# Recommendation model forward: embedding lookups, pairwise dot products, three-layer top network

A Trainium2 kernel in raw Bass, and a series of changes to it. Each change is traced through the code, then its result is given.

The batch of 512 is handled as four tiles of 128, and PE, ACT and DVE walk the same static list `STEPS`. Ten tables of 1000 rows are looked up by one-hot matmuls into `acc`, with each table split into `th` and `tl`. The other 16 are gathered by Pool into the `xg` ring, four features to a chunk, transposed by PE into `flip` and copied by ACT into `xT`. The `gram` steps form the pairwise products, which DVE rearranges into `z`, and `fold`, `top1`, `top2` and `top3` run the top network with weights that SP loads in pieces. Counting semaphores order everything between queues, each attached to the instruction or transfer whose completion it signals.

## The inputs

The reference program's inputs, by name, type and shape:

~~~text
r_dense_features: float32 [512, 128]
ids: int32 [512, 26]
tbl_0: float32 [1250, 128]
tbl_1: float32 [125000, 128]
tbl_2: float32 [12500, 128]
tbl_3: float32 [1000, 128]
tbl_4: float32 [12500, 128]
tbl_5: float32 [12500, 128]
tbl_6: float32 [1000, 128]
tbl_7: float32 [1250, 128]
tbl_8: float32 [1000, 128]
tbl_9: float32 [1250, 128]
tbl_10: float32 [12500, 128]
tbl_11: float32 [1250, 128]
tbl_12: float32 [12500, 128]
tbl_13: float32 [1000, 128]
tbl_14: float32 [12500, 128]
tbl_15: float32 [12500, 128]
tbl_16: float32 [1000, 128]
tbl_17: float32 [12500, 128]
tbl_18: float32 [12500, 128]
tbl_19: float32 [1000, 128]
tbl_20: float32 [1000, 128]
tbl_21: float32 [1000, 128]
tbl_22: float32 [1000, 128]
tbl_23: float32 [1000, 128]
tbl_24: float32 [1000, 128]
tbl_25: float32 [1000, 128]
W_top1: float32 [607, 512]
b_top1: float32 [512]
W_top2: float32 [512, 256]
b_top2: float32 [256]
W_top3: float32 [256, 1]
~~~

## The kernel

This version passes the check below.

~~~python
import numpy as np
import concourse.bass as bass
from concourse import mybir
from contextlib import ExitStack
F32 = mybir.dt.float32
F32R = mybir.dt.float32r
I32 = mybir.dt.int32
ALU = mybir.AluOpType
ACT = mybir.ActivationFunctionType
B, D, NT = 512, 128, 26
ROWS = [1250, 125000, 12500, 1000, 12500, 12500, 1000, 1250, 1000, 1250, 12500, 1250, 12500, 1000,
        12500, 12500, 1000, 12500, 12500, 1000, 1000, 1000, 1000, 1000, 1000, 1000]
N_ONEHOT = 10
SMALL = [f for f in range(NT) if ROWS[f] == 1000]
ONEHOT = SMALL[len(SMALL) - N_ONEHOT:]
GATHERED = [f for f in range(NT) if f not in ONEHOT]
NG = len(GATHERED)
F = NT + 1
SLOTS = [0] + [f + 1 for f in GATHERED + ONEHOT]
TILES = B // 128
CHUNK = 4
CHUNKS = [(c, min(c + CHUNK, NG + 1)) for c in range(1, NG + 1, CHUNK)]
NC_T = len(CHUNKS)
R = 8
GRP = 32
HALF = GRP // 2
PAD = 5
NPAIR = F // 2
ZROWS = F + NPAIR
ZI = 9
ZC = F // ZI
ZK = ZI * NPAIR
H1, H2 = 512, 256
N1, N2 = H1 // 128, H2 // 128
COST = {"onehot": 39, "chunk": 5, "gram": 20, "dense": 10, "fold": 5, "top1": 30, "top2": 18, "top3": 5}
GATHER_COST, FIRST_GATHER, START = 12.5, 50, 57
def schedule():
    steps, now = [], START
    def add(*step):
        nonlocal now
        steps.append(step)
        now += COST[step[0]]
    def next_chunk():
        return sum(s[0] == "chunk" for s in steps)
    def gathered(q):
        tile, c = divmod(q, NC_T)
        return FIRST_GATHER + 22 + GATHER_COST * (tile * NG + CHUNKS[c][1] - 1)
    def add_chunk(tile):
        q = next_chunk()
        if q < NC_T * min(tile + 1, TILES) and gathered(q) <= now:
            add("chunk", q)
    for i in range(N_ONEHOT):
        add("onehot", i)
        add_chunk(1)
    for t in range(TILES):
        rest = [(s, t - 1) for s in ("fold", "top1", "top2", "top3")] if t else []
        while (q := next_chunk()) < NC_T * (t + 1):
            if gathered(q) <= now or not rest:
                now = max(now, gathered(q))
                add("chunk", q)
            else:
                add(*rest.pop(0))
        for step in rest:
            add(*step)
        for h in range(2):
            add("gram", t, h)
            add_chunk(t + 1)
        add("dense", t)
        add_chunk(t + 1)
    for s in ("fold", "top1", "top2", "top3"):
        add(s, TILES - 1)
    return steps
STEPS = schedule()
FLIPS = {step: n + 1 for n, step in enumerate(x for x in STEPS if x[0] == "chunk")}
XG_RING = 10
OH_RING = 16
TAB_RING = 3
WARM_UP = 8
def build(nc, tables, onehot_tables, gather_ids, onehot_ids, dense, w1z, w1d, w2, w3, b1, b2, out):
    with ExitStack() as ctx:
        def sb(name, shape, dt=F32):
            return ctx.enter_context(nc.sbuf_tensor(name, shape, dt))
        def bank(name):
            return ctx.enter_context(nc.psum_tensor(name, [128, 512], F32))
        def sem(name):
            return ctx.enter_context(nc.semaphore(name))
        xT = sb("xT", [128, TILES, 128 * F + PAD])
        tab = sb("tab", [128, TAB_RING, R, D])
        tab_ids = sb("tab_ids", [128, TAB_RING, B], I32)
        th = sb("th", [128, 2, R, D], F32R)
        tl = sb("tl", [128, 2, R, D], F32R)
        oh = sb("oh", [128, OH_RING, B], F32R)
        xg = sb("xg", [128, XG_RING, CHUNK, D])
        dnT = sb("dnT", [D, B])
        gids = sb("gids", [128, TILES * NG], I32)
        gram_sb = sb("gram_sb", [128, F, GRP])
        zfull = sb("zfull", [128, ZROWS, GRP])
        z = sb("z", [128, ZC * ZK])
        zT = sb("zT", [ZK, ZC, 128])
        w1z_sb = sb("w1z_sb", [ZK, ZC, H1])
        w1d_sb = sb("w1d_sb", [128, 2, H1])
        w2_sb = sb("w2_sb", [128, N1, H2])
        small = sb("small", [128, N2 + N1 + N2])
        w3_sb, b1_sb, b2_sb = small[:, 0:N2], small[:, N2:N2 + N1], small[:, N2 + N1:]
        h1 = sb("h1", [128, N1, 128])
        h2 = sb("h2", [128, N2, 128])
        ident = sb("ident", [128, 128])
        rowno = sb("rowno", [128, R])
        rowneg = sb("rowneg", [128, 1])
        y = sb("y", [1, B])
        acc = [bank(f"acc{i}") for i in range(2)]
        flip = [bank(f"flip{i}") for i in range(2)]
        prod = [bank(f"prod{i}") for i in range(2)]
        fold, last = bank("fold"), bank("last")
        gids_in, dense_in, w1d_in, w1z_in, w2_in, small_in = map(sem, ("gids_in", "dense_in", "w1d_in", "w1z_in", "w2_in", "small_in"))
        first_in, first_ids_in = [sem(f"first_in{i}") for i in range(2)], sem("first_ids_in")
        tab_in = [sem(f"tab_in{i}") for i in range(TAB_RING)]
        xg_in = [sem(f"xg_in{i}") for i in range(XG_RING)]
        ident_zero, ident_ready, rowno_ready = sem("ident_zero"), sem("ident_ready"), sem("rowno_ready")
        rowneg_ready = sem("rowneg_ready")
        th_ready, tl_ready = sem("th_ready"), sem("tl_ready")
        oh_dve, oh_act, distance = sem("oh_dve"), sem("oh_act"), sem("distance")
        oh_used, oh_out = sem("oh_used"), sem("oh_out")
        flipped, flip_out = sem("flipped"), sem("flip_out")
        prod_done, prod_out_act, prod_out_dve = sem("prod_done"), sem("prod_out_act"), sem("prod_out_dve")
        pad_ready, turned, z_ready, folded, zT_ready = sem("pad_ready"), sem("turned"), sem("z_ready"), sem("folded"), sem("zT_ready")
        wd_ready, dense_ready = sem("wd_ready"), sem("dense_ready")
        top1_done, h1_act, h1_dve = sem("top1_done"), sem("h1_act"), sem("h1_dve")
        top2_done, h2_act, h2_dve = sem("top2_done"), sem("h2_act"), sem("h2_dve")
        top3_done, y_ready, y_out = sem("top3_done"), sem("y_ready"), sem("y_out")
        def tab_count(i):
            return 32 * (i // TAB_RING + (i % TAB_RING > 0))
        def gathers_through(q):
            return sum(CHUNKS[k % NC_T][1] - CHUNKS[k % NC_T][0] for k in range(q % XG_RING, q + 1, XG_RING))
        def features(t):
            return xT[:, t, 0:128 * F].rearrange("p (b f) -> p b f", f=F)
        def products_out(copy, h):
            return copy(gram_sb[:, :, HALF * h:HALF * h + HALF],
                        prod[h][:, 0:HALF * F].rearrange("p (j f) -> p f j", f=F))
        block = ctx.enter_context(nc.Block())
        @block.sync
        def _(sp):
            def load_table(i):
                if i >= TAB_RING:
                    sp.wait_ge(tl_ready, i - TAB_RING + 4)
                    sp.wait_ge(oh_dve, (R - 1) * (i - TAB_RING + 1))
                    sp.wait_ge(oh_act, i - TAB_RING + 1)
                sp.dma_start(tab_ids[:, i % TAB_RING, :],
                             onehot_ids[i:i + 1, :].to_broadcast((128, B))).then_inc(tab_in[i % TAB_RING], 16)
                sp.dma_start(tab[:, i % TAB_RING, :, :], onehot_tables[i]).then_inc(tab_in[i % TAB_RING], 16)
            sp.dma_start(gids[:, :], gather_ids).then_inc(gids_in, 16)
            for half in range(2):
                rows = slice(R // 2 * half, R // 2 * (half + 1))
                sp.dma_start(tab[:, 0, rows, :], onehot_tables[0][:, rows, :]).then_inc(first_in[half], 16)
            load_table(1)
            sp.dma_start(dnT[:, :], dense).then_inc(dense_in, 16)
            load_table(2)
            for i in range(TAB_RING, N_ONEHOT):
                load_table(i)
            sp.dma_start(w3_sb, w3).then_inc(small_in, 16)
            sp.dma_start(b1_sb, b1).then_inc(small_in, 16)
            sp.dma_start(b2_sb, b2).then_inc(small_in, 16)
            pieces = [(w1d_sb[:, :, 128 * n:128 * n + 128], w1d[:, :, 128 * n:128 * n + 128], w1d_in) for n in range(N1)]
            pieces += [(w1z_sb[:, c, 256 * n:256 * n + 256], w1z[:, c, 256 * n:256 * n + 256], w1z_in)
                       for c in range(ZC) for n in range(2)]
            pieces += [(w2_sb[:, n, :], w2[:, n, :], w2_in) for n in range(N1)]
            for k, (to, piece, landed) in enumerate(pieces):
                if k:
                    sp.wait_ge(pieces[k - 1][2], 16 * sum(p[2] is pieces[k - 1][2] for p in pieces[:k]))
                sp.dma_start(to, piece).then_inc(landed, 16)
            sp.wait_ge(y_ready, TILES)
            sp.dma_start(out, y[:, :]).then_inc(y_out, 16)
            sp.wait_ge(y_out, 16)
        @block.gpsimd
        def _(pool):
            nc.gpsimd.iota(rowno[:, :], [[1, R]], base=0, channel_multiplier=R,
                           allow_small_or_imprecise_dtypes=True).then_inc(rowno_ready, 1)
            nc.gpsimd.memset(ident[:, :], 0.0).then_inc(ident_zero, 1)
            pool.wait_ge(ident_zero, 1)
            nc.gpsimd.affine_select(out=ident[:, :], in_=ident[:, :], compare_op=ALU.not_equal, fill=1.0, base=0,
                                    pattern=[[-1, 128]], channel_multiplier=1).then_inc(ident_ready, 1)
            pool.wait_ge(gids_in, 16)
            for q in range(TILES * NC_T):
                t, (lo, hi) = q // NC_T, CHUNKS[q % NC_T]
                if q >= XG_RING:
                    pool.wait_ge(flipped, FLIPS["chunk", q - XG_RING])
                for s in range(lo, hi):
                    n = t * NG + s - 1
                    pool.indirect_dma_start(xg[:, q % XG_RING, s - lo, :], None, tables[s - 1],
                                            bass.IndirectOffsetOnAxis(ap=gids[:, n:n + 1], axis=0)
                                            ).then_inc(xg_in[q % XG_RING], 16)
        @block.scalar
        def _(act):
            def table_hi(i):
                if i:
                    act.wait_ge(tab_in[i % TAB_RING], tab_count(i))
                if i >= 2:
                    act.wait_ge(oh_used, R * (i - 1))
                for r in range(0, R, R if i else R // 4):
                    part = slice(r, r + (R if i else R // 4))
                    if i == 0:
                        act.wait_ge(first_in[r // (R // 2)], 16)
                    nc.scalar.copy(th[:, i % 2, part, :], tab[:, i % TAB_RING, part, :]).then_inc(th_ready, 1)
            def last_onehot(i):
                n = R * i + R - 1
                if n >= OH_RING:
                    act.wait_ge(oh_used, n - OH_RING + 1)
                nc.scalar.activation(oh[:, n % OH_RING, :], tab_ids[:, i % TAB_RING, :], ACT.Abs,
                                     bias=rowneg[:, :]).then_inc(distance, 1)
                act.wait_ge(distance, i + 1)
                nc.scalar.activation(oh[:, n % OH_RING, :], oh[:, n % OH_RING, :].bitcast(F32), ACT.Relu,
                                     bias=1.0, scale=-1.0).then_inc(oh_act, 1)
            act.dma_start(tab_ids[:, 0, :], onehot_ids[0:1, :].to_broadcast((128, B))).then_inc(first_ids_in, 16)
            act.wait_ge(rowno_ready, 1)
            nc.scalar.mul(rowneg[:, :], rowno[:, R - 1:R], -1.0).then_inc(rowneg_ready, 1)
            table_hi(0)
            act.wait_ge(rowneg_ready, 1)
            act.wait_ge(first_ids_in, 16)
            last_onehot(0)
            for step in STEPS:
                kind, t = step[0], step[1]
                if kind == "onehot":
                    if t + 1 < N_ONEHOT:
                        table_hi(t + 1)
                        last_onehot(t + 1)
                    act.wait_ge(oh_used, R * (t + 1))
                    nc.scalar.copy(xT[:, :, 0:128 * F].rearrange("p t (b f) -> p t b f", f=F)[:, :, :, NG + 1 + t],
                                   acc[t % 2][:, :].rearrange("p (t b) -> p t b", b=128)).then_inc(oh_out, 1)
                elif kind == "chunk":
                    tile, (lo, hi) = t // NC_T, CHUNKS[t % NC_T]
                    act.wait_ge(flipped, FLIPS[step])
                    nc.scalar.copy(features(tile)[:, :, lo:hi],
                                   flip[FLIPS[step] % 2][:, 0:128 * (hi - lo)].rearrange("p (f b) -> p b f", b=128)
                                   ).then_inc(flip_out, 1)
                elif kind == "gram" and step[2] == 0:
                    act.wait_ge(prod_done, 2 * t + 1)
                    if t:
                        act.wait_ge(turned, t)
                    products_out(nc.scalar.copy, 0).then_inc(prod_out_act, 1)
                elif kind == "top1":
                    if t == 0:
                        act.wait_ge(small_in, 48)
                    act.wait_ge(top1_done, 2 * t + 1)
                    for n in range(2):
                        nc.scalar.activation(h1[:, n, :], acc[0][:, 128 * n:128 * n + 128], ACT.Relu,
                                             bias=b1_sb[:, n:n + 1]).then_inc(h1_act, 1)
                elif kind == "top2":
                    act.wait_ge(top2_done, N2 * t + 1)
                    nc.scalar.activation(h2[:, 0, :], fold[:, 0:128], ACT.Relu, bias=b2_sb[:, 0:1]
                                         ).then_inc(h2_act, 1)
                elif kind == "top3":
                    act.wait_ge(top3_done, t + 1)
                    nc.scalar.copy(y[:, 128 * t:128 * t + 128], last[0:1, 128:256]).then_inc(y_ready, 1)
        @block.vector
        def _(dve):
            def table_lo(i, part):
                nc.vector.tensor_tensor(tl[:, i % 2, part, :], tab[:, i % TAB_RING, part, :],
                                        th[:, i % 2, part, :].bitcast(F32), ALU.subtract).then_inc(tl_ready, 1)
            def onehot_columns(i, j):
                n = R * i + j
                if n >= OH_RING:
                    dve.wait_ge(oh_used, n - OH_RING + 1)
                nc.vector.tensor_scalar(oh[:, n % OH_RING, :], tab_ids[:, i % TAB_RING, :], rowno[:, j:j + 1],
                                        None, ALU.is_equal).then_inc(oh_dve, 1)
            def build_onehot(i):
                dve.wait_ge(th_ready, i + 4)
                if i >= 2:
                    dve.wait_ge(oh_used, R * (i - 1))
                table_lo(i, slice(0, R))
                for j in range(R - 1):
                    onehot_columns(i, j)
            nc.vector.memset(xT[:, :, 128 * F:], 0.0).then_inc(pad_ready, 1)
            dve.wait_ge(rowno_ready, 1)
            dve.wait_ge(first_ids_in, 16)
            for part in range(4):
                for j in range(R // 4 * part, min(R // 4 * (part + 1), R - 1)):
                    onehot_columns(0, j)
                dve.wait_ge(th_ready, part + 1)
                table_lo(0, slice(R // 4 * part, R // 4 * (part + 1)))
            for step in STEPS:
                kind, t = step[0], step[1]
                if kind == "onehot":
                    if t + 1 < N_ONEHOT:
                        build_onehot(t + 1)
                    else:
                        dve.wait_ge(dense_in, 16)
                        nc.vector.tensor_copy(xT[:, :, 0:128 * F].rearrange("p t (b f) -> p t b f", f=F)[:, :, :, 0],
                                              dnT[:, :].rearrange("p (t b) -> p t b", b=128)).then_inc(dense_ready, 1)
                        dve.wait_ge(w1d_in, 16 * N1)
                        nc.vector.tensor_tensor(w1d_sb[:, 0, :], w1d_sb[:, 0, :], w1d_sb[:, 1, :], ALU.add
                                                ).then_inc(wd_ready, 1)
                elif kind == "gram" and step[2] == 1:
                    dve.wait_ge(prod_done, 2 * t + 2)
                    products_out(nc.vector.tensor_copy, 1).then_inc(prod_out_dve, 1)
                    dve.wait_ge(prod_out_act, t + 1)
                    dve.wait_ge(prod_out_dve, t + 1)
                    nc.vector.transpose(zfull[:, 0:F, :], gram_sb[:, :, :])
                    nc.vector.transpose(zfull[:, F:ZROWS, :], gram_sb[:, 0:NPAIR, :]).then_inc(turned, 1)
                    dve.wait_ge(turned, t + 1)
                    pairs = bass.AP(zfull, GRP, [[ZROWS * GRP, 128], [(GRP + 1) * ZI, ZC], [GRP, NPAIR], [GRP + 1, ZI]])
                    nc.vector.tensor_copy(z[:, :].rearrange("p (c k i) -> p c k i", c=ZC, i=ZI), pairs
                                          ).then_inc(z_ready, 1)
                elif kind == "fold":
                    dve.wait_ge(folded, t + 1)
                    nc.vector.tensor_copy(zT[:, :, :].rearrange("p c b -> p (c b)"), fold[0:ZK, 0:128 * ZC]
                                          ).then_inc(zT_ready, 1)
                elif kind == "top1":
                    if t == 0:
                        dve.wait_ge(small_in, 48)
                    dve.wait_ge(top1_done, 2 * t + 2)
                    for n in range(2, N1):
                        nc.vector.tensor_scalar(h1[:, n, :], acc[1][:, 128 * (n - 2):128 * (n - 1)], b1_sb[:, n:n + 1], 0.0,
                                                ALU.add, ALU.max).then_inc(h1_dve, 1)
                elif kind == "top2":
                    dve.wait_ge(top2_done, N2 * t + 2)
                    nc.vector.tensor_scalar(h2[:, 1, :], last[:, 0:128], b2_sb[:, 1:2], 0.0,
                                            ALU.add, ALU.max).then_inc(h2_dve, 1)
        @block.tensor
        def _(pe):
            pe.wait_ge(ident_ready, 1)
            for _ in range(WARM_UP):
                nc.tensor.matmul(prod[0][:, 0:128], ident[:, :], ident[:, :], start=True, stop=True)
            for step in STEPS:
                kind, t = step[0], step[1]
                if kind == "onehot":
                    if t:
                        pe.wait_ge(tl_ready, t + 4)
                    if t >= 2:
                        pe.wait_ge(oh_out, t - 1)
                    for j in range(R):
                        n = R * t + j
                        if t == 0:
                            pe.wait_ge(tl_ready, j // (R // 4) + 1)
                        if j < R - 1:
                            pe.wait_ge(oh_dve, (R - 1) * t + j + 1)
                        else:
                            pe.wait_ge(oh_act, t + 1)
                        nc.tensor.matmul(acc[t % 2][:, :], th[:, t % 2, j, :], oh[:, n % OH_RING, :], start=(j == 0), stop=False)
                        nc.tensor.matmul(acc[t % 2][:, :], tl[:, t % 2, j, :], oh[:, n % OH_RING, :], start=False,
                                         stop=(j == R - 1)).then_inc(oh_used, 1)
                elif kind == "chunk":
                    tile, (lo, hi) = t // NC_T, CHUNKS[t % NC_T]
                    pe.wait_ge(xg_in[t % XG_RING], 16 * gathers_through(t))
                    if FLIPS[step] > 2:
                        pe.wait_ge(flip_out, FLIPS[step] - 2)
                    for s in range(lo, hi):
                        done = nc.tensor.transpose(flip[FLIPS[step] % 2][:, 128 * (s - lo):128 * (s - lo) + 128],
                                                   xg[:, t % XG_RING, s - lo, :], ident[:, :])
                    done.then_inc(flipped, 1)
                elif kind == "gram":
                    h = step[2]
                    if h == 0:
                        pe.wait_ge(flip_out, FLIPS["chunk", NC_T * (t + 1) - 1])
                        pe.wait_ge(oh_out, N_ONEHOT)
                        pe.wait_ge(dense_ready, 1)
                        pe.wait_ge(pad_ready, 1)
                    if t:
                        pe.wait_ge(prod_out_dve if h else prod_out_act, t)
                    for j in range(HALF):
                        for s in range(4):
                            f0 = F * (GRP * s + HALF * h + j)
                            done = nc.tensor.matmul(prod[h][GRP * s:GRP * s + GRP, F * j:F * j + F],
                                                    xT[:, t, f0:f0 + GRP], xT[:, t, f0:f0 + F], start=True, stop=True)
                    done.then_inc(prod_done, 1)
                elif kind == "dense":
                    if t == 0:
                        pe.wait_ge(wd_ready, 1)
                    for n in range(N1):
                        nc.tensor.matmul(acc[n // 2][:, 128 * (n % 2):128 * (n % 2) + 128], w1d_sb[:, 0, 128 * n:128 * n + 128],
                                         dnT[:, 128 * t:128 * t + 128], start=(n % 2 == 0), stop=False,
                                         skip_group_check=True)
                elif kind == "fold":
                    pe.wait_ge(z_ready, t + 1)
                    for c in range(ZC):
                        done = nc.tensor.transpose(fold[0:ZK, 128 * c:128 * c + 128], z[:, ZK * c:ZK * c + ZK],
                                                   ident[:, :])
                    done.then_inc(folded, 1)
                elif kind == "top1":
                    if t == 0:
                        pe.wait_ge(w1z_in, 16 * 2 * ZC)
                    pe.wait_ge(zT_ready, t + 1)
                    for n in range(N1):
                        for c in range(ZC):
                            done = nc.tensor.matmul(acc[n // 2][:, 128 * (n % 2):128 * (n % 2) + 128],
                                                    w1z_sb[:, c, 128 * n:128 * n + 128], zT[:, c, :],
                                                    start=False, stop=(c == ZC - 1), skip_group_check=True)
                        if n % 2:
                            done.then_inc(top1_done, 1)
                elif kind == "top2":
                    if t == 0:
                        pe.wait_ge(w2_in, 16 * N1)
                    else:
                        pe.wait_ge(y_ready, t)
                    for m, out_m in enumerate((fold[:, 0:128], last[:, 0:128])):
                        for n in range(N1):
                            pe.wait_ge(h1_dve if n >= 2 else h1_act, 2 * t + n % 2 + 1)
                            done = nc.tensor.matmul(out_m, w2_sb[:, n, 128 * m:128 * m + 128],
                                                    h1[:, n, :], start=(n == 0), stop=(n == N1 - 1))
                        done.then_inc(top2_done, 1)
                elif kind == "top3":
                    if t == 0:
                        pe.wait_ge(small_in, 48)
                    for m in range(N2):
                        pe.wait_ge(h2_act if m == 0 else h2_dve, t + 1)
                    for m in range(N2):
                        done = nc.tensor.matmul(last[0:1, 128:256], w3_sb[:, m:m + 1], h2[:, m, :],
                                                start=(m == 0), stop=(m == N2 - 1))
                    done.then_inc(top3_done, 1)
def pair_rows():
    i0, i1 = np.triu_indices(F, k=1)
    row = {(a, b): D + n for n, (a, b) in enumerate(zip(i0.tolist(), i1.tolist()))}
    rows = []
    for c in range(ZC):
        for k in range(NPAIR):
            for i in range(ZI):
                a, b = SLOTS[ZI * c + i], SLOTS[(ZI * c + i + 1 + k) % F]
                rows.append(row[min(a, b), max(a, b)])
    return np.array(rows)
def kernel(**inputs):
    import concourse.bacc as _bacc
    from concourse import mybir as _mybir
    from concourse.bass_utils import run_bass_kernel_spmd as _run
    a = {n: np.asarray(v) for n, v in inputs.items()}
    ids = a["ids"].reshape(TILES, 128, NT)
    dense = a["r_dense_features"].T
    one = np.zeros((N_ONEHOT, 128 * R, D), np.float32)
    for i, f in enumerate(ONEHOT):
        one[i, :ROWS[f]] = a[f"tbl_{f}"]
    W1 = a["W_top1"]
    w1z = W1[pair_rows()]
    arrays = {f"table_{f}": a[f"tbl_{f}"] for f in GATHERED}
    arrays["onehot_tables"] = one.reshape(N_ONEHOT, 128, R, D)
    arrays["gather_ids"] = ids[:, :, GATHERED].transpose(1, 0, 2).reshape(128, TILES * NG)
    arrays["onehot_ids"] = ids[:, :, ONEHOT].transpose(2, 0, 1).reshape(N_ONEHOT, B)
    arrays["dense"] = dense
    arrays["w1z"] = w1z.reshape(ZC, ZK, H1).transpose(1, 0, 2)
    arrays["w1d"] = np.stack([W1[:D], W1[-D:]], axis=1)
    arrays["w2"] = a["W_top2"].reshape(N1, 128, H2).transpose(1, 0, 2)
    arrays["w3"] = a["W_top3"].reshape(N2, 128).T
    arrays["b1"] = a["b_top1"].reshape(N1, 128).T
    arrays["b2"] = a["b_top2"].reshape(N2, 128).T
    arrays = {n: np.ascontiguousarray(v) for n, v in arrays.items()}
    nc = _bacc.Bacc("TRN2", target_bir_lowering=False, num_devices=1)
    ap = {n: nc.dram_tensor(n, v.shape, _mybir.dt.from_np(v.dtype), kind="ExternalInput").ap()
          for n, v in arrays.items()}
    out = nc.dram_tensor("out", (1, B), _mybir.dt.float32, kind="ExternalOutput").ap()
    build(nc, [ap[f"table_{f}"] for f in GATHERED], *(ap[n] for n in (
        "onehot_tables", "gather_ids", "onehot_ids", "dense", "w1z", "w1d", "w2", "w3", "b1", "b2")), out)
    r = _run(nc, [arrays], core_ids=[0])
    return r.results[0]["out"].reshape(B, 1)
~~~

## The check

Each version is built for the chip and then run in the instruction-level simulator with its race detector on. The run must end, and the outputs must be finite and agree with the reference within bounds. A version can fail by a data race (a PSUM bank conflict among them), a semaphore race, a deadlock, NaN or inf, wrong values, a read of memory that it has not written, or a refusal by the build. The simulator fills memory that was never written with NaN and refuses most reads of bytes that still belong to an earlier tile.

## Change 1, to the kernel above

~~~diff
--- before.py
+++ after.py
@@ -112,7 +112,7 @@
         flip = [bank(f"flip{i}") for i in range(2)]
         prod = [bank(f"prod{i}") for i in range(2)]
         fold, last = bank("fold"), bank("last")
-        gids_in, dense_in, w1d_in, w1z_in, w2_in, small_in = map(sem, ("gids_in", "dense_in", "w1d_in", "w1z_in", "w2_in", "small_in"))
+        gids_in, dense_in, w1_in, w2_in, small_in = map(sem, ("gids_in", "dense_in", "w1_in", "w2_in", "small_in"))
         first_in, first_ids_in = [sem(f"first_in{i}") for i in range(2)], sem("first_ids_in")
         tab_in = [sem(f"tab_in{i}") for i in range(TAB_RING)]
         xg_in = [sem(f"xg_in{i}") for i in range(XG_RING)]
@@ -157,17 +157,12 @@
             load_table(2)
             for i in range(TAB_RING, N_ONEHOT):
                 load_table(i)
+            sp.dma_start(w1d_sb[:, :, :], w1d).then_inc(w1_in, 16)
+            sp.dma_start(w1z_sb[:, :, :], w1z).then_inc(w1_in, 16)
+            sp.dma_start(w2_sb[:, :, :], w2).then_inc(w2_in, 16)
             sp.dma_start(w3_sb, w3).then_inc(small_in, 16)
             sp.dma_start(b1_sb, b1).then_inc(small_in, 16)
             sp.dma_start(b2_sb, b2).then_inc(small_in, 16)
-            pieces = [(w1d_sb[:, :, 128 * n:128 * n + 128], w1d[:, :, 128 * n:128 * n + 128], w1d_in) for n in range(N1)]
-            pieces += [(w1z_sb[:, c, 256 * n:256 * n + 256], w1z[:, c, 256 * n:256 * n + 256], w1z_in)
-                       for c in range(ZC) for n in range(2)]
-            pieces += [(w2_sb[:, n, :], w2[:, n, :], w2_in) for n in range(N1)]
-            for k, (to, piece, landed) in enumerate(pieces):
-                if k:
-                    sp.wait_ge(pieces[k - 1][2], 16 * sum(p[2] is pieces[k - 1][2] for p in pieces[:k]))
-                sp.dma_start(to, piece).then_inc(landed, 16)
             sp.wait_ge(y_ready, TILES)
             sp.dma_start(out, y[:, :]).then_inc(y_out, 16)
             sp.wait_ge(y_out, 16)
@@ -286,7 +281,7 @@
                         dve.wait_ge(dense_in, 16)
                         nc.vector.tensor_copy(xT[:, :, 0:128 * F].rearrange("p t (b f) -> p t b f", f=F)[:, :, :, 0],
                                               dnT[:, :].rearrange("p (t b) -> p t b", b=128)).then_inc(dense_ready, 1)
-                        dve.wait_ge(w1d_in, 16 * N1)
+                        dve.wait_ge(w1_in, 32)
                         nc.vector.tensor_tensor(w1d_sb[:, 0, :], w1d_sb[:, 0, :], w1d_sb[:, 1, :], ALU.add
                                                 ).then_inc(wd_ready, 1)
                 elif kind == "gram" and step[2] == 1:
@@ -364,6 +359,7 @@
                     done.then_inc(prod_done, 1)
                 elif kind == "dense":
                     if t == 0:
+                        pe.wait_ge(w1_in, 32)
                         pe.wait_ge(wd_ready, 1)
                     for n in range(N1):
                         nc.tensor.matmul(acc[n // 2][:, 128 * (n % 2):128 * (n % 2) + 128], w1d_sb[:, 0, 128 * n:128 * n + 128],
@@ -376,8 +372,6 @@
                                                    ident[:, :])
                     done.then_inc(folded, 1)
                 elif kind == "top1":
-                    if t == 0:
-                        pe.wait_ge(w1z_in, 16 * 2 * ZC)
                     pe.wait_ge(zT_ready, t + 1)
                     for n in range(N1):
                         for c in range(ZC):
@@ -388,7 +382,7 @@
                             done.then_inc(top1_done, 1)
                 elif kind == "top2":
                     if t == 0:
-                        pe.wait_ge(w2_in, 16 * N1)
+                        pe.wait_ge(w2_in, 16)
                     else:
                         pe.wait_ge(y_ready, t)
                     for m, out_m in enumerate((fold[:, 0:128], last[:, 0:128])):
~~~

The chained weight pieces become one transfer each for `w1d_sb`, `w1z_sb` and `w2_sb`; the first two share `w1_in`, and the tensor engine's wait for `w1z_sb` moves from `top1` to `dense`. Two things are to be checked: whether `w1_in` at 32 means that both its transfers have landed in full, and whether the first `dense` wait precedes every read of `w1z_sb`.

Two transfers raise `w1_in`, those of `w1d_sb` and `w1z_sb`, each by 16. The Trainium skill's page "DMA: Bandwidth & Descriptors" says that such a transfer uses the largest k up to 16 that divides its slowest dimension, and that the issuing queue adds the other 16 − k at once. The 128 partitions of `w1d_sb` give 16 engines; the 117 of `w1z_sb` give 13, with 3 counts added early. A smaller count would therefore say little, but 32 is the whole sum and needs the last engine of both. DVE and PE each await 32, so each sees both transfers complete.

The reads of `w1z_sb` are the `top1` matmuls. `schedule()` adds `add("dense", t)` for tile 0 in the pass t = 0, and that tile's `top1` from `rest` in the pass t = 1. PE meets `pe.wait_ge(w1_in, 32)` before its first `dense` matmul, so every `top1` follows it, and the buffer is written once. `w2_sb` is now one transfer worth 16, and `top2` awaits exactly 16.

Verdict: it passes the check.

Result: the version passed the check.

## Change 2, to the kernel above

~~~diff
--- before.py
+++ after.py
@@ -376,8 +376,6 @@
                                                    ident[:, :])
                     done.then_inc(folded, 1)
                 elif kind == "top1":
-                    if t == 0:
-                        pe.wait_ge(w1z_in, 16 * 2 * ZC)
                     pe.wait_ge(zT_ready, t + 1)
                     for n in range(N1):
                         for c in range(ZC):
~~~

The tensor engine's wait on `w1z_in` before the first `top1` step is removed, leaving the wait on `zT_ready` there. Two things are to be checked: whether the waits left ahead of `top1`, `wd_ready` and `zT_ready` among them, imply that all six pieces of `w1z_sb` have landed, and whether the sync queue's chain through `w1z_in` orders those pieces before any signal that the tensor engine awaits by then.

PE's `wd_ready` comes from DVE's add on `w1d_sb`, which stands behind `dve.wait_ge(w1d_in, 16 * N1)`, a count of 64. It proves the four `w1d_sb` pieces. `zT_ready` comes from DVE's copy of `fold`, which follows `folded`, `z_ready` and the `gram` products; these lead back to the embeddings and `dnT`. Neither carries anything about `w1z_in`.

SP's chain holds piece k = 4, the first of `w1z_sb`, until `w1d_in` reaches 64. That is the same count that releases DVE, so DVE's add and the first `w1z_sb` load start from one event with no order between them. The six pieces then follow one another, raising `w1z_in` to 96. The waits on `w1z_in` belong to SP; the last of them gates the first `w2_sb` piece, which raises `w2_in`. PE awaits `w2_in` in `top2`, after `top1`.

So the first `top1` matmul reads `w1z_sb[:, c, 128 * n:128 * n + 128]` having observed `w1z_in` at nothing, while SP's transfer into that slice is unordered with it: a data race.

Verdict: it fails with a data race.

Result: the version failed with a data race.

~~~text
RaceCondition: Single-core race (core 0)
READ(w1z_sb) without proper synchronization with prior op WRITE(w1z_sb) that updates w1z_in to 16, but this READ only waited on w1z_in >= 0. The prior op is SDMA packets on HWDGE queue of SP (qSPDynamicHW) engines 0,1,2,3,4,5,6,7,8,9,10,11,12 (#29 on engine 0).
Prior Instruction I-106 :  SP DMACopy wait:S[w1d_in]>=64 out=[dt.float32@w1z_sb_set:[[1536, 117], [1, 256]]] in=[dt.float32@w1z_set:[[1536, 117], [1, 256]]] queue=qSPDynamicHW mode=Copy oob_is_err=True cce_op=AluOpType.bypass single_packet=False ant_dge_precooked=True  update:S[w1z_in]+=16
[cut]
~~~

## Change 3, to the kernel above

~~~diff
--- before.py
+++ after.py
@@ -388,7 +388,7 @@
                             done.then_inc(top1_done, 1)
                 elif kind == "top2":
                     if t == 0:
-                        pe.wait_ge(w2_in, 16 * N1)
+                        pe.wait_ge(w2_in, 16)
                     else:
                         pe.wait_ge(y_ready, t)
                     for m, out_m in enumerate((fold[:, 0:128], last[:, 0:128])):
~~~

The tensor engine's wait on `w2_in` before the first `top2` step is lowered from `16 * N1` to 16. Two things are to be checked: whether `w2_in` at 16 means that every slice of `w2_sb` the `top2` matmuls read has landed, and whether the waits on `h1_act` and `h1_dve` inside `top2` order any slice that the lowered count leaves out.

Four pieces load `w2_sb`, one for each n from 0 to 3, and each adds 16 to `w2_in`. SP holds the piece for n = 1 until `w2_in` is at least 16, the next until 32, and the last until 48. A count of 16 thus proves slice 0 alone, and the count that releases PE is the one that lets SP issue slice 1. The `top2` loop reads `w2_sb[:, n, 128 * m:128 * m + 128]` for all four values of n.

Inside the loop, at t = 0, PE awaits `h1_act` at 1 and 2 and `h1_dve` at 1 and 2. ACT and DVE raise these after `small_in` and `top1_done`. The `top1` matmuls stand behind `w1z_in` at 96, the count at which SP may issue slice 0, so nothing here speaks for slices 1 to 3.

The waits therefore allow this order: slice 0 lands, PE passes its wait and multiplies by it, and the n = 1 matmul reads slice 1 before SP has issued its transfer. That read takes memory of `w2_sb` that was never written.

Verdict: it reads memory that it has not written, or goes out of bounds.

Result: the version read memory that it had not written, or went out of bounds.

~~~text
RuntimeError: Attempt to read data for sbuf tensor w2_sb (id: 21) accessed memory that's uninitialized
~~~
